# A change to a kernel

A Trainium2 kernel in Tile for eight cores. Each change is traced through the code before it is run; then its result is given, and at the end why.

## The inputs

From the reference program:

~~~python
kernel_name = 'mk_metaformer_d1_conv_nhwc256_r2_977fab'
~~~

The reference program's inputs, by name, type and shape, before any split over the cores:

~~~text
x: bfloat16 [4, 32, 32, 128]
L0_conv_w_offset: bfloat16 [3, 3, 128, 27]
L0_conv_b_offset: bfloat16 [27]
L0_conv_filt: bfloat16 [128, 128, 3, 3]
L0_ffn_gate_w: bfloat16 [128, 8]
L0_ffn_gate_b: bfloat16 [8]
L0_ffn_W1: bfloat16 [8, 128, 256]
L0_ffn_b1: bfloat16 [8, 256]
L0_ffn_W2: bfloat16 [8, 256, 128]
L0_ffn_b2: bfloat16 [8, 128]
~~~

## The kernel

This version passes the check below.

~~~python
import numpy as np
import concourse.bass as bass
from concourse import mybir
F32 = mybir.dt.float32
BF16 = mybir.dt.bfloat16
F16 = mybir.dt.float16
ALU = mybir.AluOpType
ACT = mybir.ActivationFunctionType
CORES = 8
TILES = 4
CHUNKS = 6
E = 8
def input_shard_spec():
    return {"x": (("core_a", "core_b"), None, None, None)}
def kernel(tc, ins, outs):
    nc = tc.nc
    out = outs[0]
    x = ins["x"].rearrange("b h w c -> (b h w) c")
    p = np.arange(128)
    a, w = p // 32, p % 32
    base = np.zeros((128, 27), np.float32)
    base[:, 0:9] = (a + 2)[:, None]
    base[:, 9:18] = w[:, None] + (np.arange(9) % 3)[None, :] - 1
    tie = np.tile(-1e-6 * np.arange(8, dtype=np.float32), (128, 1))
    const_np = np.concatenate(
        [
            np.eye(128, dtype=np.float32),
            base,
            np.tile(np.arange(32, dtype=np.float32), (128, 1)),
            tie,
            a[:, None],
            a[:, None] + 4,
            np.ones((128, 1)),
        ],
        axis=1,
    ).astype(np.float32)
    const_dram = nc.inline_tensor(np.ascontiguousarray(const_np), name="const_tab")
    flags_np = np.full((2, CHUNKS + 1), 1e-6, np.float32)
    flags_np[1, CHUNKS] = 16
    flags_np[0, CHUNKS] = 0
    flags_np[0, 0] = 3e38
    flags_np[1, CHUNKS - 1] = 3e38
    flags_dram = nc.inline_tensor(flags_np, name="flag_tab")
    zeros_dram = nc.inline_tensor(np.zeros((1, 1024), np.float32), name="zero_tab")
    with (
        tc.sbuf_pool(name="cst", bufs=1) as cst,
        tc.sbuf_pool(name="wk", bufs=2) as wk,
        tc.sbuf_pool(name="big", bufs=1) as big,
        tc.psum_pool(name="pA", bufs=1) as pA,
        tc.psum_pool(name="pB", bufs=5) as pB,
        tc.psum_pool(name="pO", bufs=2) as pO,
        tc.manual_schedule(),
    ):
        nc.scalar.preload_act_table(ACT.Gelu)
        pid = nc.sync.partition_id()
        half = pid % 2
        xl = big.tile([128, CHUNKS, 128], BF16, name="xl")
        flags = cst.tile([128, CHUNKS + 1], F32, name="flags")
        cf = cst.tile([128, 198], F32, name="cf")
        woff = cst.tile([128, 9, 27], BF16, name="woff")
        boff = cst.tile([128, 27], BF16, name="boff")
        filt = cst.tile([128, 1152], BF16, name="filt")
        gw = cst.tile([128, 8], BF16, name="gw")
        gbb = cst.tile([128, 8], BF16, name="gbb")
        gwb = cst.tile([128, 8], BF16, name="gwb")
        w1b = cst.tile([128, 8, 256], BF16, name="w1b")
        b2p = cst.tile([128, 128], BF16, name="b2p")
        w1 = cst.tile([128, 8, 256], BF16, name="w1")
        w2 = cst.tile([128, 8, 2, 128], BF16, name="w2")
        warm = cst.tile([128, 512], BF16, name="warm")
        nc.vector.memset(warm[:], 0.5)
        for i in range(15):
            pw = pB.tile([128, 512], F32, name="pw", tag="B")
            nc.tensor.matmul(pw[:], lhsT=warm[:, 0:128], rhs=warm[:], start=True, stop=True)
        nc.scalar.dma_start(out=cf[:], in_=const_dram[:, :])
        nc.sync.dma_start(
            out=xl[:, 1:5, :], in_=x[bass.ds(half * 512, 512), :].rearrange("(j p) c -> p j c", p=128)
        )
        nc.sync.dma_start(
            out=xl[:, 0:6:5, :],
            in_=x[bass.ds(half * 384, 640), :].rearrange("(g p) c -> p g c", p=128)[:, 0:5:4, :],
        )
        nc.sync.dma_start(out=flags[:], in_=flags_dram[bass.ds(half, 1), :].broadcast_to([128, CHUNKS + 1]))
        nc.scalar.dma_start(out=woff[:], in_=ins["L0_conv_w_offset"].rearrange("i j c o -> c (i j) o"))
        nc.scalar.dma_start(
            out=boff[:], in_=ins["L0_conv_b_offset"].rearrange("(a o) -> a o", a=1).broadcast_to([128, 27])
        )
        nc.sync.dma_start(out=filt[:], in_=ins["L0_conv_filt"].rearrange("f c i j -> f (c i j)"))
        nc.sync.dma_start(out=w1[:], in_=ins["L0_ffn_W1"].rearrange("e d h -> d e h"))
        nc.sync.dma_start(
            out=w1b[:],
            in_=ins["L0_ffn_W1"][:, 0:1, :].rearrange("e a h -> a e h").broadcast_to([128, 8, 256]),
        )
        nc.sync.dma_start(out=w1[0:1], in_=ins["L0_ffn_b1"].rearrange("(a e) h -> a e h", a=1))
        nc.sync.dma_start(
            out=w1b[0:1].rearrange("a e h -> a (e h)"), in_=zeros_dram[:, :].bitcast(BF16)
        )
        nc.sync.dma_start(out=gw[:], in_=ins["L0_ffn_gate_w"][:, :])
        nc.sync.dma_start(out=gwb[:], in_=ins["L0_ffn_gate_w"][0:1, :].broadcast_to([128, 8]))
        nc.sync.dma_start(
            out=gbb[:], in_=ins["L0_ffn_gate_b"].rearrange("(a o) -> a o", a=1).broadcast_to([128, 8])
        )
        nc.gpsimd.memset(b2p[:], 0.0)
        nc.sync.dma_start(out=b2p[0:8, :], in_=ins["L0_ffn_b2"][:, :])
        nc.sync.dma_start(out=w2[:], in_=ins["L0_ffn_W2"].rearrange("e (k h) d -> h e k d", k=2))
        ident = cst.tile([128, 128], F16, name="ident")
        identb = cst.tile([128, 128], BF16, name="identb")
        basec = cst.tile([128, 27], F32, name="basec")
        mhalf = cst.tile([128, 8], F32, name="mhalf")
        iota = cf[:, 155:187]
        lo_y, hi_y, ones = cf[:, 195:196], cf[:, 196:197], cf[:, 197:198]
        xT = [big.tile([128, CHUNKS, 4, 32], F16, name=f"xT{i}") for i in range(3)]
        xTr = [v[:].rearrange("c j r w -> c (j r) w") for v in xT]
        Z = [[big.tile([128, 3, 128], F16, name=f"Z{ki}_{j}") for j in range(5)] for ki in range(3)]
        filtT = cst.tile([128, 9, 128], F16, name="filtT")
        offA = big.tile([128, TILES, 27], F32, name="offA")
        off = [offA[:, t] for t in range(TILES)]
        mkA = big.tile([128, TILES, 9], F32, name="mkA")
        okA = big.tile([128, TILES, 9], F32, name="okA")
        tres = [big.tile([128, 2, 128], F32, name=f"tres{q}") for q in range(2)]
        xn2T = [big.tile([128, 2, 128], F16, name=f"xn2T{q}") for q in range(2)]
        xn2s = [big.tile([128, 128], F16, name=f"xn2_{t}") for t in range(TILES)]
        cwp = [big.tile([128, 2, 128], F16, name=f"cwp{q}") for q in range(2)]
        cws = [big.tile([128, 2, 8], F32, name=f"cw{q}") for q in range(2)]
        w1c = cst.tile([128, 8, 256], F16, name="w1c")
        gwc = cst.tile([128, 8], F16, name="gwc")
        gbt = cst.tile([128, 8], F32, name="gbt")
        nc.gpsimd.memset(mhalf[:], -0.5)
        nc.gpsimd.memset(xTr[0][:, :, 0:1], 0.0)
        nc.gpsimd.memset(xTr[2][:, :, 31:32], 0.0)
        nc.vector.tensor_copy(ident[:], cf[:, 0:128])
        nc.gpsimd.tensor_copy(identb[:], cf[:, 0:128])
        nc.gpsimd.tensor_tensor(basec[:], cf[:, 128:155], boff[:], ALU.add)
        GROUPS = [slice(1, 3), slice(3, 5), slice(0, 6, 5)]
        mv = [big.tile([128, 2, 2], F32, name=f"mv{g}") for g in range(3)]
        rs = [big.tile([128, 2], F32, name=f"rs{g}") for g in range(3)]
        nm = [big.tile([128, 2], F32, name=f"nm{g}") for g in range(3)]
        xn = [big.tile([128, 2, 128], F16, name=f"xn{g}") for g in range(3)]
        pxs = [None] * 3
        def ln_stats(g):
            xg = xl[:, GROUPS[g], :]
            st = wk.tile([128, 2, 6], F32, name="st")
            for i in range(2):
                nc.vector.bn_stats(st[:, i, :], xg[:, i, :])
            for i in range(2):
                nc.vector.bn_aggr(mv[g][:, i, :], st[:, i, :])
            if g < 2:
                nc.vector.tensor_scalar_add(rs[g][:], mv[g][:, :, 1], 1e-6)
            else:
                nc.vector.tensor_tensor(rs[g][:], mv[g][:, :, 1], flags[:, 0:6:5], ALU.add)
            nc.gpsimd.tensor_tensor(rs[g][:], rs[g][:], mhalf[:, 0:2], ALU.pow)
        def ln_norm(g):
            xg = xl[:, GROUPS[g], :]
            nc.vector.scalar_tensor_tensor(nm[g][:], mv[g][:, :, 0], -1.0, rs[g][:], ALU.mult, ALU.mult)
            px = pB.tile([128, 2, 4, 32], F16, name="px", tag="B")
            nc.scalar.activation(xn[g][:, 1, :], xg[:, 1, :], ACT.Identity, bias=nm[g][:, 1:2], scale=rs[g][:, 1:2])
            nc.vector.tensor_scalar(xn[g][:, 0, :], xg[:, 0, :], rs[g][:, 0:1], nm[g][:, 0:1], ALU.mult, ALU.add)
            for i in range(2):
                nc.tensor.transpose(px[:, i].rearrange("c r w -> c (r w)"), xn[g][:, i, :], ident[:])
            pxs[g] = px
        def ln_copy(g):
            px, sl = pxs[g], GROUPS[g]
            nc.scalar.copy(xT[1][:, sl], px[:])
            nc.vector.tensor_copy(xT[0][:, sl, :, 1:32], px[:, :, :, 0:31])
            nc.vector.tensor_copy(xT[2][:, sl, :, 0:31], px[:, :, :, 1:32])
        def filt_transposes():
            fv = filt[:].rearrange("f (c k) -> f k c", k=9)
            for g in range(3):
                pt = pB.tile([128, 3, 128], BF16, name="pt", tag="B")
                for k in range(3):
                    nc.tensor.transpose(pt[:, k, :], fv[:, 3 * g + k, :], identb[:])
                eng = nc.scalar.copy if g != 1 else nc.vector.tensor_copy
                eng(filtT[:, 3 * g : 3 * g + 3, :], pt[:])
        def make_off(t):
            po = pO.tile([128, 27], F32, name="po", tag="O")
            for k in range(9):
                ki, kj = divmod(k, 3)
                r = 4 * t + 3 + ki
                nc.tensor.matmul(
                    po[:],
                    lhsT=xTr[kj][:, r : r + 4, :].rearrange("c r w -> c (r w)"),
                    rhs=woff[:, k, :],
                    start=(k == 0),
                    stop=(k == 8),
                )
            nc.vector.tensor_add(off[t], po[:], basec[:])
            nc.scalar.activation(mkA[:, t], off[t][:, 18:27], ACT.Tanh, scale=0.5)
            nc.vector.tensor_scalar(okA[:, t], off[t][:, 0:9], lo_y, None, ALU.is_ge)
            nc.vector.scalar_tensor_tensor(okA[:, t], off[t][:, 0:9], hi_y, okA[:, t], ALU.is_le, ALU.mult)
        def make_z(j, ki):
            pz = pB.tile([128, 3, 128], F32, name="pz", tag="B")
            r = 4 * j + 1 + ki
            nc.tensor.matmul(
                pz[:],
                lhsT=xTr[1][:, r : r + 4, :].rearrange("c r w -> c (r w)"),
                rhs=filtT[:, 3 * ki : 3 * ki + 3, :],
                start=True,
                stop=True,
            )
            nc.scalar.copy(Z[ki][j][:], pz[:])
        hxs, hys, dds, mks = {}, {}, {}, {}
        def hat_dist(t, eng):
            dd = wk.tile([128, 9, 40], F32, name="dd")
            eng.tensor_tensor(
                dd[:, :, 0:32],
                off[t][:, 9:18].unsqueeze(2).to_broadcast([128, 9, 32]),
                iota.unsqueeze(1).to_broadcast([128, 9, 32]),
                ALU.subtract,
            )
            eng.tensor_tensor(
                dd[:, :, 32:40],
                off[t][:, 0:9].unsqueeze(2).to_broadcast([128, 9, 8]),
                iota[:, 0:8].unsqueeze(1).to_broadcast([128, 9, 8]),
                ALU.subtract,
            )
            nc.scalar.activation(dd[:], dd[:], ACT.Abs)
            nc.gpsimd.tensor_scalar(mkA[:, t], mkA[:, t], 0.5, 0.5, ALU.mult, ALU.add)
            mk = wk.tile([128, 9], F32, name="mk")
            nc.gpsimd.tensor_tensor(mk[:], mkA[:, t], okA[:, t], ALU.mult)
            dds[t], mks[t] = dd, mk
        def hat_weights(t):
            hh = wk.tile([128, 9, 40], F16, name="hh")
            nc.vector.tensor_scalar(hh[:], dds[t][:], 1.0, -1.0, ALU.min, ALU.add)
            hy = wk.tile([128, 9, 8, 2], F16, name="hy")
            nc.vector.tensor_tensor(
                hy[:],
                hh[:, :, 32:40].unsqueeze(3).to_broadcast([128, 9, 8, 2]),
                mks[t][:].unsqueeze(2).unsqueeze(3).to_broadcast([128, 9, 8, 2]),
                ALU.mult,
            )
            hxs[t], hys[t] = hh, hy
        SEQ = [1, 0, 2, 3]
        STEPS = [(t, ki) for t in SEQ for ki in range(3)]
        STs, pss, Ss, pcs = {}, {}, {}, {}
        def products(t, ki):
            hh, hy = hxs[t], hys[t]
            ST = wk.tile([128, 3, 8, 16, 2], F16, name="ST", bufs=4)
            for kj in (2, 0, 1):
                k = 3 * ki + kj
                eng = nc.gpsimd if kj == 2 and ki < 2 else nc.vector
                eng.tensor_tensor(
                    ST[:, kj],
                    hy[:, k].unsqueeze(2).to_broadcast([128, 8, 16, 2]),
                    hh[:, k, 0:32].rearrange("p (a b) -> p a b", b=2).unsqueeze(1).to_broadcast([128, 8, 16, 2]),
                    ALU.mult,
                )
            STs[t, ki] = ST
        def transposes(t, ki):
            ps = pB.tile([128, 3, 2, 128], F16, name="ps", tag="B")
            for kj in range(3):
                for ch in range(2):
                    nc.tensor.transpose(
                        ps[:, kj, ch, :],
                        STs[t, ki][:, kj, 4 * ch : 4 * ch + 4].rearrange("p a b c -> p (a b c)"),
                        ident[:],
                    )
            s = wk.tile([128, 3, 2, 128], F16, name="S", bufs=4)
            if ki == 0:
                nc.scalar.copy(s[:], ps[:])
            else:
                nc.vector.tensor_copy(s[:], ps[:])
            Ss[t, ki] = s
        def gather(t, ki):
            if ki == 0:
                pcs[t] = pO.tile([128, 128], F32, name="pc", tag="O")
            for kj in range(3):
                for ch in range(2):
                    nc.tensor.matmul(
                        pcs[t][:],
                        lhsT=Ss[t, ki][:, kj, ch, :],
                        rhs=Z[ki][t + ch][:, kj, :],
                        start=(ki == 0 and kj == 0 and ch == 0),
                        stop=(ki == 2 and kj == 2 and ch == 1),
                    )
        ln2 = {}
        def residual(t):
            q, i = divmod(t, 2)
            nc.vector.tensor_add(tres[q][:, i, :], pcs[t][:], xl[:, 1 + t, :])
        def ln2_stats(t):
            q, i = divmod(t, 2)
            tr = tres[q][:, i, :]
            st2 = wk.tile([128, 6], F32, name="st2")
            mv2 = wk.tile([128, 2], F32, name="mv2")
            nc.vector.bn_stats(st2[:], tr)
            nc.vector.bn_aggr(mv2[:], st2[:])
            rs2 = wk.tile([128, 1], F32, name="rs2")
            nc.vector.tensor_scalar_add(rs2[:], mv2[:, 1:2], 1e-5)
            nc.gpsimd.tensor_tensor(rs2[:], rs2[:], mhalf[:, 0:1], ALU.pow)
            ln2[t] = (mv2, rs2)
        def ln2_norm(t):
            q, i = divmod(t, 2)
            mv2, rs2 = ln2[t]
            nm2 = wk.tile([128, 1], F32, name="nm2")
            nc.vector.scalar_tensor_tensor(nm2[:], mv2[:, 0:1], -1.0, rs2[:], ALU.mult, ALU.mult)
            nc.vector.tensor_scalar(
                xn2s[t][:, 1:128], tres[q][:, i, 1:128], rs2[:], nm2[:], ALU.mult, ALU.add
            )
        def ln2_transpose(t):
            q, i = divmod(t, 2)
            pt2 = pA.tile([128, 128], F16, name="pt2", tag="A")
            nc.tensor.transpose(pt2[:], xn2s[t][:], ident[:])
            nc.scalar.copy(xn2T[q][:, i, :], pt2[:])
        gts = {}
        def gate_a(q):
            pg = pA.tile([128, 2, 8], F32, name="pg", tag="A")
            for i in range(2):
                nc.tensor.matmul(pg[:, i, :], lhsT=xn2T[q][:, i, :], rhs=gwc[:], start=True, stop=True)
            lg = wk.tile([128, 2, 8], F32, name="lg")
            nc.vector.tensor_tensor(lg[:], pg[:], gbt[:].unsqueeze(1).to_broadcast([128, 2, 8]), ALU.add)
            m8 = wk.tile([128, 2, 8], F32, name="m8")
            for i in range(2):
                nc.vector.max(m8[:, i, :], lg[:, i, :])
            z = wk.tile([128, 2, 8], F32, name="z")
            nc.vector.tensor_tensor(z[:], lg[:], m8[:, :, 0:1].to_broadcast([128, 2, 8]), ALU.subtract)
            th = wk.tile([128, 2, 8], F32, name="th")
            nc.scalar.activation(th[:], z[:], ACT.Tanh, scale=0.5)
            gts[q] = (lg, m8, th)
        def gate_b(q):
            lg, m8, th = gts[q]
            den = wk.tile([128, 2, 8], F32, name="den")
            nc.vector.tensor_scalar(den[:], th[:], -1.0, 1.0, ALU.mult, ALU.add)
            nc.vector.reciprocal(den[:], den[:])
            ex = wk.tile([128, 2, 8], F32, name="ex")
            nc.vector.scalar_tensor_tensor(ex[:], th[:], 1.0, den[:], ALU.add, ALU.mult)
            sm = wk.tile([128, 2], F32, name="sm")
            nc.vector.reduce_sum(sm[:], ex[:], axis=mybir.AxisListType.X)
            nc.vector.reciprocal(sm[:], sm[:])
            sel = wk.tile([128, 2, 8], F32, name="sel")
            for i in range(2):
                nc.vector.tensor_scalar(
                    sel[:, i, :], lg[:, i, :], m8[:, i, 1:2], sm[:, i : i + 1], ALU.is_ge, ALU.mult
                )
            nc.vector.tensor_mul(cws[q][:], sel[:], ex[:])
            nc.gpsimd.tensor_copy(cwp[q][:, :, 0:8], cws[q][:])
        def expert_bias(q):
            pct = pA.tile([128, 2, 128], F16, name="pct", tag="A")
            for i in range(2):
                nc.tensor.transpose(pct[:, i, :], cwp[q][:, i, :], ident[:])
            cwT = wk.tile([128, 2, 128], F16, name="cwT")
            nc.vector.tensor_copy(cwT[:], pct[:])
            pb = pA.tile([128, 2, 128], F32, name="pb", tag="A")
            for i in range(2):
                nc.tensor.matmul(pb[:, i, :], lhsT=cwT[:, i, :], rhs=b2p[:], start=True, stop=True)
            nc.vector.tensor_add(tres[q][:], tres[q][:], pb[:])
        hs = {}
        def ffn_up(q, e):
            ph = pB.tile([128, 2, 256], F32, name="ph", tag="B")
            for kc in range(2):
                nc.tensor.matmul(
                    ph[:, kc, :],
                    lhsT=w1c[:, e, 128 * kc : 128 * kc + 128],
                    rhs=xn2T[q][:].rearrange("d t p -> d (t p)"),
                    start=True,
                    stop=True,
                )
            h = wk.tile([128, 2, 256], BF16, name="h", bufs=6)
            nc.scalar.activation(h[:], ph[:], ACT.Gelu)
            hs[q, e] = h
        mines = [big.tile([128, 2, 128], BF16, name=f"mine{q}") for q in range(2)]
        pys = {}
        def ffn_down(q, g):
            py = pO.tile([128, 2, 2, 128], F32, name="py", tag="O")
            for i in range(2):
                for j in range(2):
                    e = 2 * g + j
                    for kc in range(2):
                        nc.tensor.matmul(
                            py[:, i, j, :],
                            lhsT=hs[q, e][:, kc, 128 * i : 128 * i + 128],
                            rhs=w2[:, e, kc, :],
                            start=(kc == 0),
                            stop=(kc == 1),
                        )
            pys[q, g] = py
        def ffn_sum(q, g):
            for i in range(2):
                for j in range(2):
                    e = 2 * g + j
                    acc = tres[q][:, i, :]
                    dst = mines[q][:, i, :] if e == E - 1 else acc
                    nc.vector.scalar_tensor_tensor(
                        dst, pys[q, g][:, i, j, :], cws[q][:, i, e : e + 1], acc, ALU.mult, ALU.add
                    )
        ov = out.rearrange("b h w c -> (b h w) c").rearrange("(r t p) c -> p t r c", r=8, t=TILES, p=128)
        def send(ts, src):
            n = 128 * len(ts)
            every = big.tile([128, CORES, n], BF16, name=f"every{ts[0]}")
            with tc.collective(replica_groups=[list(range(8))], shared_outs=[every[:]], sems=1) as cc:
                (recv,) = cc.sems
                inc = cc.remote_dma_broadcast_einops(
                    every[:], src, remote_sem=recv, repeat="R p f -> S p R f"
                )
                cc.wait_inc(recv, inc, acquire=[every[:]])
            for i, t in enumerate(ts):
                eng = nc.sync if i == 0 else nc.scalar
                eng.dma_start(out=ov[:, t], in_=every[:, :, 128 * i : 128 * i + 128])
        def far_samples():
            bad = big.tile([128, TILES, 9], F32, name="bad")
            nc.vector.tensor_mul(bad[:], mkA[:], okA[:])
            nc.vector.tensor_sub(bad[:], mkA[:], bad[:])
            ya = big.tile([128, TILES, 9], F32, name="ya")
            for t in range(TILES):
                for ki in range(3):
                    nc.vector.tensor_scalar(
                        ya[:, t, 3 * ki : 3 * ki + 3],
                        off[t][:, 3 * ki : 3 * ki + 3],
                        flags[:, CHUNKS : CHUNKS + 1],
                        float(ki - 3 + 4 * t),
                        ALU.add,
                        ALU.add,
                    )
            hxa = big.tile([128, TILES, 9, 32], F16, name="hxa")
            for t in range(TILES):
                dx = wk.tile([128, 9, 32], F32, name="dx")
                nc.vector.tensor_tensor(
                    dx[:],
                    off[t][:, 9:18].unsqueeze(2).to_broadcast([128, 9, 32]),
                    iota.unsqueeze(1).to_broadcast([128, 9, 32]),
                    ALU.subtract,
                )
                nc.scalar.activation(dx[:], dx[:], ACT.Abs)
                nc.vector.tensor_scalar(hxa[:, t], dx[:], 1.0, -1.0, ALU.min, ALU.add)
            with tc.For_i(0, 8) as c:
                xc = wk.tile([128, 128], BF16, name="xc")
                nc.sync.dma_start(out=xc[:], in_=x[bass.ds(c * 128, 128), :])
                stc = wk.tile([128, 6], F32, name="stc")
                mvc = wk.tile([128, 2], F32, name="mvc")
                nc.vector.bn_stats(stc[:], xc[:])
                nc.vector.bn_aggr(mvc[:], stc[:])
                rsc = wk.tile([128, 1], F32, name="rsc")
                nc.vector.tensor_scalar_add(rsc[:], mvc[:, 1:2], 1e-6)
                nc.gpsimd.tensor_tensor(rsc[:], rsc[:], mhalf[:, 0:1], ALU.pow)
                nmc = wk.tile([128, 1], F32, name="nmc")
                nc.vector.scalar_tensor_tensor(nmc[:], mvc[:, 0:1], -1.0, rsc[:], ALU.mult, ALU.mult)
                xnc = wk.tile([128, 128], F16, name="xnc")
                nc.vector.tensor_scalar(xnc[:], xc[:], rsc[:], nmc[:], ALU.mult, ALU.add)
                pxc = pA.tile([128, 128], F16, name="pxc", tag="A")
                nc.tensor.transpose(pxc[:], xnc[:], ident[:])
                xcT = wk.tile([128, 128], F16, name="xcT")
                nc.vector.tensor_copy(xcT[:], pxc[:])
                zc = wk.tile([128, 9, 128], F16, name="zc")
                for ki in range(3):
                    pz = pB.tile([128, 3, 128], F32, name="pzc", tag="B")
                    nc.tensor.matmul(
                        pz[:], lhsT=xcT[:], rhs=filtT[:, 3 * ki : 3 * ki + 3, :], start=True, stop=True
                    )
                    nc.scalar.copy(zc[:, 3 * ki : 3 * ki + 3, :], pz[:])
                for t in range(TILES):
                    dy = wk.tile([128, 9, 4], F32, name="dy")
                    nc.vector.tensor_tensor(
                        dy[:],
                        ya[:, t].unsqueeze(2).to_broadcast([128, 9, 4]),
                        iota[:, 0:4].unsqueeze(1).to_broadcast([128, 9, 4]),
                        ALU.subtract,
                    )
                    nc.scalar.activation(dy[:], dy[:], ACT.Abs)
                    nc.vector.tensor_scalar(dy[:], dy[:], 1.0, -1.0, ALU.min, ALU.add)
                    hyc = wk.tile([128, 9, 4], F16, name="hyc")
                    nc.vector.tensor_tensor(
                        hyc[:], dy[:], bad[:, t].unsqueeze(2).to_broadcast([128, 9, 4]), ALU.mult
                    )
                    pf = pO.tile([128, 128], F32, name="pf", tag="O")
                    for ki in range(3):
                        SF = wk.tile([128, 3, 4, 32], F16, name="SF")
                        for kj in range(3):
                            k = 3 * ki + kj
                            nc.vector.tensor_tensor(
                                SF[:, kj],
                                hyc[:, k].unsqueeze(2).to_broadcast([128, 4, 32]),
                                hxa[:, t, k].unsqueeze(1).to_broadcast([128, 4, 32]),
                                ALU.mult,
                            )
                        psf = pB.tile([128, 3, 128], F16, name="psf", tag="B")
                        for kj in range(3):
                            nc.tensor.transpose(
                                psf[:, kj, :], SF[:, kj].rearrange("p a b -> p (a b)"), ident[:]
                            )
                        sf = wk.tile([128, 3, 128], F16, name="sf")
                        nc.scalar.copy(sf[:], psf[:])
                        for kj in range(3):
                            k = 3 * ki + kj
                            nc.tensor.matmul(
                                pf[:], lhsT=sf[:, kj, :], rhs=zc[:, k, :], start=(k == 0), stop=(k == 8)
                            )
                    tr = tres[t // 2][:, t % 2, :]
                    nc.vector.tensor_add(tr, tr, pf[:])
                nc.vector.tensor_scalar_add(ya[:], ya[:], -4.0)
        ln_stats(0)
        ln_stats(1)
        ln_norm(0)
        ln_copy(0)
        ln_stats(2)
        filt_transposes()
        ln_norm(1)
        ln_copy(1)
        make_off(1)
        hat_dist(1, nc.vector)
        ln_norm(2)
        ln_copy(2)
        for ki in range(3):
            make_z(1, ki)
        hat_weights(1)
        for ki in range(3):
            make_z(2, ki)
        products(1, 0)
        make_off(0)
        def ffn_consts():
            nc.gpsimd.tensor_tensor(gbt[:], cf[:, 187:195], gbb[:], ALU.add)
            nc.gpsimd.tensor_tensor(gwc[:], gw[:], gwb[:], ALU.subtract)
            for t in range(TILES):
                nc.gpsimd.memset(xn2s[t][:, 0:1], 1.0)
            for q in range(2):
                nc.gpsimd.memset(cwp[q][:], 0.0)
        def make_w1c(e, eng):
            eng.tensor_tensor(w1c[:, e, :], w1[:, e, :], w1b[:, e, :], ALU.subtract)
        cnt = cst.tile([128, 1], F32, name="cnt")
        near = cst.tile([1, 1], mybir.dt.int32, name="near")
        def count_near():
            nc.vector.reduce_sum(cnt[:], okA[:].rearrange("p t k -> p (t k)"), axis=mybir.AxisListType.X)
            pn = pA.tile([1, 1], F32, name="pn", tag="A")
            nc.tensor.matmul(pn[:], lhsT=cnt[:], rhs=ones, start=True, stop=True)
            nc.vector.tensor_copy(near[:], pn[:])
        for g, (t, ki) in enumerate(STEPS):
            idx = g // 3
            nxt = SEQ[idx + 1] if idx < 3 else None
            prv = SEQ[idx - 1] if idx else None
            if g + 1 < len(STEPS):
                products(*STEPS[g + 1])
            transposes(t, ki)
            if g:
                gather(*STEPS[g - 1])
            zj = {0: 0, 1: 3, 2: 4}.get(idx)
            if zj is not None:
                make_z(zj, ki)
            if ki == 0:
                if nxt is not None:
                    hat_dist(nxt, nc.gpsimd)
                if prv is not None:
                    residual(prv)
                    ln2_stats(prv)
            if ki == 1:
                if nxt is not None:
                    hat_weights(nxt)
                if prv is not None:
                    ln2_norm(prv)
                    ln2_transpose(prv)
            if g == 0:
                make_off(2)
            if g == 1:
                make_off(3)
            if g == 2:
                ffn_consts()
                count_near()
            if idx in (1, 2):
                for e in {0: (0, 1), 1: (2, 3), 2: ()}[ki] if idx == 1 else {0: (4, 5), 1: (6, 7), 2: ()}[ki]:
                    make_w1c(e, nc.gpsimd if e % 2 else nc.vector)
            if g == 9:
                gate_a(0)
            if g == 10:
                gate_b(0)
        gather(*STEPS[-1])
        residual(3)
        inside = nc.values_load(near[:], min_val=0, max_val=128 * 9 * TILES)
        with tc.If(inside < 128 * 9 * TILES):
            far_samples()
            for t in (0, 1, 2):
                ln2_stats(t)
                ln2_norm(t)
                ln2_transpose(t)
            gate_a(0)
            gate_b(0)
        ln2_stats(3)
        ffn_up(0, 0)
        ffn_up(0, 1)
        expert_bias(0)
        ln2_norm(3)
        ln2_transpose(3)
        for q in range(2):
            for g in range(4):
                for e in (2 * g + 2, 2 * g + 3):
                    if e < E:
                        ffn_up(q, e)
                    elif q == 0:
                        ffn_up(1, e - E)
                if q == 0 and g == 0:
                    gate_a(1)
                ffn_down(q, g)
                ffn_sum(q, g)
                if q == 0 and g == 0:
                    gate_b(1)
                if q == 0 and g == 2:
                    expert_bias(1)
            if q == 0:
                send([0, 1], mines[0][:].rearrange("p t d -> p (t d)"))
        for i in range(2):
            send([2 + i], mines[1][:, i, :])
~~~

## The check

Each version is built for the chip and then run in the instruction-level simulator with its race detector on. The run must end, and the outputs must be finite and agree with the reference within bounds. A version can fail by a data race, a semaphore race, a deadlock, NaN or inf, wrong values, a read of memory that it has not written, or a refusal by the build. The simulator fills memory that was never written with NaN and refuses most reads of bytes that still belong to an earlier tile. Tile gives a tile its slot at its first write; tiles of one tag take their slots in the order in which the code first writes them, while other ready work may be reordered; a deadlock over slots is found when the kernel is built. The race detector takes semaphore waits and drains, with what follows from them, as order. Queue order serves between TensorE's matmuls and transposes, except in the row-tile case below; on another engine it does not order a compute instruction's write after an earlier compute instruction's read, whatever the distance. It also counts as data races, when nothing orders them, two engines on one PSUM bank and 32-partition quadrant, reads included; two matmuls from different row tiles of one tiling mode into one bank and quadrant; and two Pool instructions in which different Q7 cores both read or both write the same 16 partitions, the cores being counted from each operand's start partition. A wait on an engine's compute instruction covers its earlier compute instructions. Most reads of SBUF or PSUM bytes last written under another tensor's name are refused, padding included.

## Change 1, to the kernel above

~~~diff
--- before.py
+++ after.py
@@ -69,7 +69,7 @@
         w2 = cst.tile([128, 8, 2, 128], BF16, name="w2")
         warm = cst.tile([128, 512], BF16, name="warm")
         nc.vector.memset(warm[:], 0.5)
-        for i in range(15):
+        for i in range(16):
             pw = pB.tile([128, 512], F32, name="pw", tag="B")
             nc.tensor.matmul(pw[:], lhsT=warm[:, 0:128], rhs=warm[:], start=True, stop=True)
         nc.scalar.dma_start(out=cf[:], in_=const_dram[:, :])
@@ -86,10 +86,10 @@
             out=boff[:], in_=ins["L0_conv_b_offset"].rearrange("(a o) -> a o", a=1).broadcast_to([128, 27])
         )
         nc.sync.dma_start(out=filt[:], in_=ins["L0_conv_filt"].rearrange("f c i j -> f (c i j)"))
-        nc.sync.dma_start(out=w1[:], in_=ins["L0_ffn_W1"].rearrange("e d h -> d e h"))
+        nc.sync.dma_start(out=w1[1:128], in_=ins["L0_ffn_W1"][:, 1:128, :].rearrange("e d h -> d e h"))
         nc.sync.dma_start(
-            out=w1b[:],
-            in_=ins["L0_ffn_W1"][:, 0:1, :].rearrange("e a h -> a e h").broadcast_to([128, 8, 256]),
+            out=w1b[1:128],
+            in_=ins["L0_ffn_W1"][:, 0:1, :].rearrange("e a h -> a e h").broadcast_to([127, 8, 256]),
         )
         nc.sync.dma_start(out=w1[0:1], in_=ins["L0_ffn_b1"].rearrange("(a e) h -> a e h", a=1))
         nc.sync.dma_start(
@@ -149,28 +149,31 @@
             else:
                 nc.vector.tensor_tensor(rs[g][:], mv[g][:, :, 1], flags[:, 0:6:5], ALU.add)
             nc.gpsimd.tensor_tensor(rs[g][:], rs[g][:], mhalf[:, 0:2], ALU.pow)
-        def ln_norm(g):
+        def ln_norm(g, eng):
             xg = xl[:, GROUPS[g], :]
             nc.vector.scalar_tensor_tensor(nm[g][:], mv[g][:, :, 0], -1.0, rs[g][:], ALU.mult, ALU.mult)
             px = pB.tile([128, 2, 4, 32], F16, name="px", tag="B")
-            nc.scalar.activation(xn[g][:, 1, :], xg[:, 1, :], ACT.Identity, bias=nm[g][:, 1:2], scale=rs[g][:, 1:2])
-            nc.vector.tensor_scalar(xn[g][:, 0, :], xg[:, 0, :], rs[g][:, 0:1], nm[g][:, 0:1], ALU.mult, ALU.add)
+            for i in range(2):
+                sc, bi = rs[g][:, i : i + 1], nm[g][:, i : i + 1]
+                if eng is nc.scalar and i == 1:
+                    nc.scalar.activation(xn[g][:, i, :], xg[:, i, :], ACT.Identity, bias=bi, scale=sc)
+                else:
+                    nc.vector.tensor_scalar(xn[g][:, i, :], xg[:, i, :], sc, bi, ALU.mult, ALU.add)
             for i in range(2):
                 nc.tensor.transpose(px[:, i].rearrange("c r w -> c (r w)"), xn[g][:, i, :], ident[:])
             pxs[g] = px
-        def ln_copy(g):
+        def ln_copy(g, copy):
             px, sl = pxs[g], GROUPS[g]
-            nc.scalar.copy(xT[1][:, sl], px[:])
-            nc.vector.tensor_copy(xT[0][:, sl, :, 1:32], px[:, :, :, 0:31])
-            nc.vector.tensor_copy(xT[2][:, sl, :, 0:31], px[:, :, :, 1:32])
+            copy(xT[0][:, sl, :, 1:32], px[:, :, :, 0:31])
+            copy(xT[1][:, sl], px[:])
+            copy(xT[2][:, sl, :, 0:31], px[:, :, :, 1:32])
         def filt_transposes():
             fv = filt[:].rearrange("f (c k) -> f k c", k=9)
             for g in range(3):
                 pt = pB.tile([128, 3, 128], BF16, name="pt", tag="B")
                 for k in range(3):
                     nc.tensor.transpose(pt[:, k, :], fv[:, 3 * g + k, :], identb[:])
-                eng = nc.scalar.copy if g != 1 else nc.vector.tensor_copy
-                eng(filtT[:, 3 * g : 3 * g + 3, :], pt[:])
+                nc.scalar.copy(filtT[:, 3 * g : 3 * g + 3, :], pt[:])
         def make_off(t):
             po = pO.tile([128, 27], F32, name="po", tag="O")
             for k in range(9):
@@ -185,6 +188,7 @@
                 )
             nc.vector.tensor_add(off[t], po[:], basec[:])
             nc.scalar.activation(mkA[:, t], off[t][:, 18:27], ACT.Tanh, scale=0.5)
+        def near_mask(t):
             nc.vector.tensor_scalar(okA[:, t], off[t][:, 0:9], lo_y, None, ALU.is_ge)
             nc.vector.scalar_tensor_tensor(okA[:, t], off[t][:, 0:9], hi_y, okA[:, t], ALU.is_le, ALU.mult)
         def make_z(j, ki):
@@ -198,46 +202,46 @@
                 stop=True,
             )
             nc.scalar.copy(Z[ki][j][:], pz[:])
-        hxs, hys, dds, mks = {}, {}, {}, {}
-        def hat_dist(t, eng):
-            dd = wk.tile([128, 9, 40], F32, name="dd")
+        dds = [big.tile([128, 9, 40], F32, name=f"dd{i}") for i in range(2)]
+        mks = [big.tile([128, 9], F32, name=f"mk{i}") for i in range(2)]
+        hhs = [big.tile([128, 9, 40], F16, name=f"hh{i}") for i in range(2)]
+        hys = [big.tile([128, 9, 8, 2], F16, name=f"hy{i}") for i in range(2)]
+        def hat_dist(t, eng, ks=slice(0, 9)):
+            dd, mk, n = dds[t % 2][:, ks], mks[t % 2], ks.stop - ks.start
             eng.tensor_tensor(
                 dd[:, :, 0:32],
-                off[t][:, 9:18].unsqueeze(2).to_broadcast([128, 9, 32]),
-                iota.unsqueeze(1).to_broadcast([128, 9, 32]),
+                off[t][:, 9:18][:, ks].unsqueeze(2).to_broadcast([128, n, 32]),
+                iota.unsqueeze(1).to_broadcast([128, n, 32]),
                 ALU.subtract,
             )
             eng.tensor_tensor(
                 dd[:, :, 32:40],
-                off[t][:, 0:9].unsqueeze(2).to_broadcast([128, 9, 8]),
-                iota[:, 0:8].unsqueeze(1).to_broadcast([128, 9, 8]),
+                off[t][:, 0:9][:, ks].unsqueeze(2).to_broadcast([128, n, 8]),
+                iota[:, 0:8].unsqueeze(1).to_broadcast([128, n, 8]),
                 ALU.subtract,
             )
-            nc.scalar.activation(dd[:], dd[:], ACT.Abs)
-            nc.gpsimd.tensor_scalar(mkA[:, t], mkA[:, t], 0.5, 0.5, ALU.mult, ALU.add)
-            mk = wk.tile([128, 9], F32, name="mk")
-            nc.gpsimd.tensor_tensor(mk[:], mkA[:, t], okA[:, t], ALU.mult)
-            dds[t], mks[t] = dd, mk
-        def hat_weights(t):
-            hh = wk.tile([128, 9, 40], F16, name="hh")
-            nc.vector.tensor_scalar(hh[:], dds[t][:], 1.0, -1.0, ALU.min, ALU.add)
-            hy = wk.tile([128, 9, 8, 2], F16, name="hy")
+            nc.scalar.activation(dd, dd, ACT.Abs)
+            if ks.start == 0:
+                nc.gpsimd.tensor_scalar(mkA[:, t], mkA[:, t], 0.5, 0.5, ALU.mult, ALU.add)
+                nc.gpsimd.tensor_tensor(mk[:], mkA[:, t], okA[:, t], ALU.mult)
+        def hat_weights(t, ks=slice(0, 9)):
+            hh, hy, n = hhs[t % 2][:, ks], hys[t % 2][:, ks], ks.stop - ks.start
+            nc.vector.tensor_scalar(hh, dds[t % 2][:, ks], 1.0, -1.0, ALU.min, ALU.add)
             nc.vector.tensor_tensor(
-                hy[:],
-                hh[:, :, 32:40].unsqueeze(3).to_broadcast([128, 9, 8, 2]),
-                mks[t][:].unsqueeze(2).unsqueeze(3).to_broadcast([128, 9, 8, 2]),
+                hy,
+                hh[:, :, 32:40].unsqueeze(3).to_broadcast([128, n, 8, 2]),
+                mks[t % 2][:, ks].unsqueeze(2).unsqueeze(3).to_broadcast([128, n, 8, 2]),
                 ALU.mult,
             )
-            hxs[t], hys[t] = hh, hy
         SEQ = [1, 0, 2, 3]
         STEPS = [(t, ki) for t in SEQ for ki in range(3)]
         STs, pss, Ss, pcs = {}, {}, {}, {}
         def products(t, ki):
-            hh, hy = hxs[t], hys[t]
+            hh, hy = hhs[t % 2], hys[t % 2]
             ST = wk.tile([128, 3, 8, 16, 2], F16, name="ST", bufs=4)
             for kj in (2, 0, 1):
                 k = 3 * ki + kj
-                eng = nc.gpsimd if kj == 2 and ki < 2 else nc.vector
+                eng = nc.gpsimd if kj == 2 and ki < 2 and (t, ki) != STEPS[0] else nc.vector
                 eng.tensor_tensor(
                     ST[:, kj],
                     hy[:, k].unsqueeze(2).to_broadcast([128, 8, 16, 2]),
@@ -373,8 +377,8 @@
                         )
             pys[q, g] = py
         def ffn_sum(q, g):
-            for i in range(2):
-                for j in range(2):
+            for j in range(2):
+                for i in range(2):
                     e = 2 * g + j
                     acc = tres[q][:, i, :]
                     dst = mines[q][:, i, :] if e == E - 1 else acc
@@ -392,8 +396,7 @@
                 )
                 cc.wait_inc(recv, inc, acquire=[every[:]])
             for i, t in enumerate(ts):
-                eng = nc.sync if i == 0 else nc.scalar
-                eng.dma_start(out=ov[:, t], in_=every[:, :, 128 * i : 128 * i + 128])
+                nc.sync.dma_start(out=ov[:, t], in_=every[:, :, 128 * i : 128 * i + 128])
         def far_samples():
             bad = big.tile([128, TILES, 9], F32, name="bad")
             nc.vector.tensor_mul(bad[:], mkA[:], okA[:])
@@ -487,23 +490,26 @@
                 nc.vector.tensor_scalar_add(ya[:], ya[:], -4.0)
         ln_stats(0)
         ln_stats(1)
-        ln_norm(0)
-        ln_copy(0)
+        filt_transposes()
+        ln_norm(0, nc.scalar)
+        ln_copy(0, nc.scalar.copy)
         ln_stats(2)
-        filt_transposes()
-        ln_norm(1)
-        ln_copy(1)
+        ln_norm(1, nc.vector)
+        ln_copy(1, nc.vector.tensor_copy)
+        ln_norm(2, nc.scalar)
         make_off(1)
-        hat_dist(1, nc.vector)
-        ln_norm(2)
-        ln_copy(2)
+        hat_dist(1, nc.vector, slice(0, 3))
+        near_mask(1)
+        hat_weights(1, slice(0, 3))
+        products(1, 0)
+        hat_dist(1, nc.vector, slice(3, 9))
+        ln_copy(2, nc.scalar.copy)
         for ki in range(3):
             make_z(1, ki)
-        hat_weights(1)
-        for ki in range(3):
             make_z(2, ki)
-        products(1, 0)
+        hat_weights(1, slice(3, 9))
         make_off(0)
+        near_mask(0)
         def ffn_consts():
             nc.gpsimd.tensor_tensor(gbt[:], cf[:, 187:195], gbb[:], ALU.add)
             nc.gpsimd.tensor_tensor(gwc[:], gw[:], gwb[:], ALU.subtract)
@@ -532,32 +538,28 @@
             zj = {0: 0, 1: 3, 2: 4}.get(idx)
             if zj is not None:
                 make_z(zj, ki)
-            if ki == 0:
-                if nxt is not None:
+            if nxt is not None:
+                if ki == 0:
                     hat_dist(nxt, nc.gpsimd)
-                if prv is not None:
+                if ki == 1:
+                    hat_weights(nxt)
+            if prv is not None:
+                if ki == 1:
                     residual(prv)
                     ln2_stats(prv)
-            if ki == 1:
-                if nxt is not None:
-                    hat_weights(nxt)
-                if prv is not None:
+                if ki == 2:
                     ln2_norm(prv)
                     ln2_transpose(prv)
-            if g == 0:
-                make_off(2)
-            if g == 1:
-                make_off(3)
+            if g < 2:
+                make_off(2 + g)
+                near_mask(2 + g)
             if g == 2:
                 ffn_consts()
                 count_near()
-            if idx in (1, 2):
-                for e in {0: (0, 1), 1: (2, 3), 2: ()}[ki] if idx == 1 else {0: (4, 5), 1: (6, 7), 2: ()}[ki]:
-                    make_w1c(e, nc.gpsimd if e % 2 else nc.vector)
-            if g == 9:
+            if 1 <= g <= 8:
+                make_w1c(g - 1, nc.vector)
+            if g == 10:
                 gate_a(0)
-            if g == 10:
-                gate_b(0)
         gather(*STEPS[-1])
         residual(3)
         inside = nc.values_load(near[:], min_val=0, max_val=128 * 9 * TILES)
@@ -568,11 +570,10 @@
                 ln2_norm(t)
                 ln2_transpose(t)
             gate_a(0)
-            gate_b(0)
         ln2_stats(3)
         ffn_up(0, 0)
         ffn_up(0, 1)
-        expert_bias(0)
+        gate_b(0)
         ln2_norm(3)
         ln2_transpose(3)
         for q in range(2):
@@ -582,14 +583,14 @@
                         ffn_up(q, e)
                     elif q == 0:
                         ffn_up(1, e - E)
-                if q == 0 and g == 0:
-                    gate_a(1)
                 ffn_down(q, g)
                 ffn_sum(q, g)
-                if q == 0 and g == 0:
+                if g == 0:
+                    expert_bias(q)
+                if q == 0 and g == 1:
+                    gate_a(1)
+                if q == 0 and g == 2:
                     gate_b(1)
-                if q == 0 and g == 2:
-                    expert_bias(1)
             if q == 0:
                 send([0, 1], mines[0][:].rearrange("p t d -> p (t d)"))
         for i in range(2):
~~~

### Trace

1. The diff, hunk by hunk.
 - Warm-up: 16 matmuls instead of 15, tag "B" of `pB`.
 - Weights: `w1` and `w1b` are loaded on partitions 1 to 127 only; partition 0 comes from the unchanged DMAs.
 - `ln_norm(g, eng)` and `ln_copy(g, copy)` choose engines; `filt_transposes` copies only on ScalarE.
 - `make_off` loses the two `okA` writes, which move to a new `near_mask(t)`.
 - `dd`, `mk`, `hh`, `hy` become pairs in `big`, indexed `t % 2`; `hat_dist` and `hat_weights` take a tap slice `ks`.
 - `products`: the first step runs entirely on VectorE.
 - `ffn_sum` swaps its loops; `send` stores only on the sync queue.
 - Prologue: reordered, with taps 0:3 of t=1 processed before taps 3:9.
 - Step loop: residual, LN2 and `w1c` move; `gate_a(0)` goes to g=10 and `gate_b(0)` leaves the loop.
 - Tail: `gate_b(0)` leaves the `tc.If` body and follows it; `expert_bias`, `gate_a(1)` and `gate_b(1)` move.

2. Warm-up. Sixteen first writes on five slots make the last `pw` number 15, on slot 0 if counted in rotation. Each tile is written once and never read, so its slot becomes free after its matmul. No wait is added that depends on a later instruction. Closed.

3. Weight loads. Does any byte of `w1` or `w1b` lose its writer? `w1[1:128]` takes source rows 1:128, shape [127, 8, 256] on both sides. `w1[0:1]` still comes from `ins["L0_ffn_b1"]`. `w1b[1:128]` takes a [127, 8, 256] broadcast, and `w1b[0:1]` comes from `zeros_dram[:, :].bitcast(BF16)`, 2048 values. All 128 partitions are written before `make_w1c`. The 127-partition DMA may use fewer engines by the Trainium skill's "DMA: Bandwidth & Descriptors", which costs speed and leaves the result alone. Closed.

4. `ln_norm` and `ln_copy`. For g=0 and g=2, ScalarE does i=1 and VectorE does i=0; for g=1 VectorE does both. The expressions are the same scale and bias. `ln_copy` writes `xT[0][..., 1:32]`, all of `xT[1]`, and `xT[2][..., 0:31]`; the edge columns come from the two GpSimd memsets. PSUM is read by ScalarE or VectorE, both legal. `pxs[2]` is filled by `ln_norm(2, nc.scalar)` and consumed by the later `ln_copy(2, ...)`; between them only `pO` tiles are opened by `make_off(1)`, and `products` opens no PSUM. Closed.

5. Does `make_off(1)` have its rows before `ln_copy(2)`? r runs from 4*1+3 = 7 to 9, and each read covers rows r to r+3, so 7 to 12. Row group j covers 4j to 4j+3: groups 1 to 3, which are in `GROUPS[0]` (1, 2) and `GROUPS[1]` (3, 4). Both were copied. Closed. `make_off(0)` needs rows 3 to 8, thus group 0, and it follows `ln_copy(2)`.

6. `okA`. Who writes `okA[:, 1]` before its first read? The prologue order is:
 `make_off(1)`, `hat_dist(1, nc.vector, slice(0, 3))`, `near_mask(1)`, `hat_weights(1, slice(0, 3))`.
 `make_off(1)` now ends at `nc.scalar.activation(mkA[:, t], off[t][:, 18:27], ACT.Tanh, scale=0.5)`; it no longer touches `okA`.
 `hat_dist` with `ks.start == 0` runs `nc.gpsimd.tensor_tensor(mk[:], mkA[:, t], okA[:, t], ALU.mult)` with t=1.
 The only writers of `okA` are the two VectorE instructions in `near_mask`, and the first call to it anywhere is `near_mask(1)`, one line later.

7. Can anything rescue that read? `okA = big.tile([128, TILES, 9], F32, name="okA")` has no memset. Dependencies come from the traced order, so the multiply is an earlier reader and `near_mask(1)` a later writer; the write must wait for the read. The tile has not even had its first write, so it has no slot of its own at that point. The second call, `hat_dist(1, nc.vector, slice(3, 9))`, has `ks.start == 3` and does not redo the multiply. So `mks[1]` for t=1 rests on nine values per partition that nothing has written. They feed `hys[1]` through `hat_weights`, then every product of t=1. This is a fault on every core and every schedule.

8. The other t values. t=0: `near_mask(0)` stands before the loop and `hat_dist(0)` is at g=0. t=2: mask at g=0, distance at g=3. t=3: mask at g=1, distance at g=6. `count_near` at g=2 follows all four masks. Only t=1 is affected.

9. Two-deep buffers by parity. The sequence 1, 0, 2, 3 uses indices 1, 0, 0, 1, so t=0 and t=2 share. `hat_weights(2)` at g=4 overwrites `hhs[0]` and `hys[0]`; the last reader, `products(0, 2)`, is STEPS[5], issued at the start of g=4, ahead of it. `hat_dist(2)` at g=3 overwrites `dds[0]` and `mks[0]`, last read by `hat_weights(0)` at g=1. Tile orders each write after those readers. Also `products(1, 0)` reads k = 0 to 2 only, which `hat_weights(1, slice(0, 3))` wrote; `products(1, 1)` comes after slice 3:9. Closed.

10. `gate_b(0)` after the `If`. Which tiles does it read? `gate_a(0)` at g=10 stores `gts[0] = (lg, m8, th)`. Tracing the `If` body calls `gate_a(0)` again and replaces `gts[0]` with tiles written only inside the branch. The call after the branch unpacks these. When `inside` equals 4608 the branch is skipped, and `lg`, `m8`, `th` of that second call were never written under those names. Previously `gate_b(0)` was inside the branch, and what followed read the fixed `cws` and `cwp`. This is a second read of unwritten tiles, on the path where all samples are near.

11. The rest, briefly. `expert_bias(0)` follows `gate_b(0)`, and `expert_bias(1)` at q=1, g=0 follows `gate_b(1)` at q=0, g=2. It adds into `tres[q]` after `ffn_sum(q, 0)` and before the e=7 result goes to `mines`, so the sum is kept. Residual of t=1 at g=4 follows its last gather at g=3. `make_w1c` covers e = 0 to 7 at g = 1 to 8, after the loads; `gwc` and `gbt` come at g=2. `ffn_sum` keeps j order per i, so `acc` is complete when e=7 is written to `mines`. The stores in `send` only move to another queue.

12. Weighing. The read of `okA[:, 1]` ahead of `near_mask(1)` is met first, in the prologue, and holds on every schedule and input. The stale handles of `gate_b(0)` come later and depend on the branch. Both are reads of tiles nothing has written; NaN from the fill would be only the consequence. The forecast is a failure by a read of unwritten memory.

Verdict before the run: it reads memory that it has not written, or goes out of bounds (chance of passing: 2 in 100).

### Result

The version read memory that it had not written, or went out of bounds.

~~~text
concourse.bass_interp.WorkerFailure: Worker process crashed during simulation: 1 (exit code 1), 2 (exit code 1), 3 (exit code 1), 4 (exit code 1), 5 (exit code 1), 6 (exit code 1), 7 (exit code 1), 8 (exit code 1)
Worker 1 raised RuntimeError: Attempt to read data for sbuf tensor okA_206 (id: 45) accessed memory that's uninitialized
(The other workers' errors are in this exception's `raised`, and on stderr.)
~~~

## Why change 1 failed

Another version passed the same check. Against the failing version (the hunks that bear on the fault; one other is left out):

~~~diff
--- before.py
+++ after.py
@@ -221,23 +223,22 @@
                 ALU.subtract,
             )
             nc.scalar.activation(dd, dd, ACT.Abs)
-            if ks.start == 0:
-                nc.gpsimd.tensor_scalar(mkA[:, t], mkA[:, t], 0.5, 0.5, ALU.mult, ALU.add)
-                nc.gpsimd.tensor_tensor(mk[:], mkA[:, t], okA[:, t], ALU.mult)
+        def hat_mask(t):
+            nc.gpsimd.tensor_scalar(mkA[:, t], mkA[:, t], 0.5, 0.5, ALU.mult, ALU.add)
+            nc.gpsimd.tensor_tensor(mks[SLOT[t]][:], mkA[:, t], okA[:, t], ALU.mult)
         def hat_weights(t, ks=slice(0, 9)):
-            hh, hy, n = hhs[t % 2][:, ks], hys[t % 2][:, ks], ks.stop - ks.start
-            nc.vector.tensor_scalar(hh, dds[t % 2][:, ks], 1.0, -1.0, ALU.min, ALU.add)
+            hh, hy, n = hhs[SLOT[t]][:, ks], hys[SLOT[t]][:, ks], ks.stop - ks.start
+            nc.vector.tensor_scalar(hh, dds[SLOT[t]][:, ks], 1.0, -1.0, ALU.min, ALU.add)
             nc.vector.tensor_tensor(
                 hy,
                 hh[:, :, 32:40].unsqueeze(3).to_broadcast([128, n, 8, 2]),
-                mks[t % 2][:, ks].unsqueeze(2).unsqueeze(3).to_broadcast([128, n, 8, 2]),
+                mks[SLOT[t]][:, ks].unsqueeze(2).unsqueeze(3).to_broadcast([128, n, 8, 2]),
                 ALU.mult,
             )
-        SEQ = [1, 0, 2, 3]
         STEPS = [(t, ki) for t in SEQ for ki in range(3)]
         STs, pss, Ss, pcs = {}, {}, {}, {}
         def products(t, ki):
-            hh, hy = hhs[t % 2], hys[t % 2]
+            hh, hy = hhs[SLOT[t]], hys[SLOT[t]]
             ST = wk.tile([128, 3, 8, 16, 2], F16, name="ST", bufs=4)
             for kj in (2, 0, 1):
                 k = 3 * ki + kj
@@ -304,23 +305,22 @@
             pt2 = pA.tile([128, 128], F16, name="pt2", tag="A")
             nc.tensor.transpose(pt2[:], xn2s[t][:], ident[:])
             nc.scalar.copy(xn2T[q][:, i, :], pt2[:])
-        gts = {}
+        lgs = [big.tile([128, 2, 8], F32, name=f"lg{q}") for q in range(2)]
+        m8s = [big.tile([128, 2, 8], F32, name=f"m8{q}") for q in range(2)]
+        ths = [big.tile([128, 2, 8], F32, name=f"th{q}") for q in range(2)]
         def gate_a(q):
             pg = pA.tile([128, 2, 8], F32, name="pg", tag="A")
             for i in range(2):
                 nc.tensor.matmul(pg[:, i, :], lhsT=xn2T[q][:, i, :], rhs=gwc[:], start=True, stop=True)
-            lg = wk.tile([128, 2, 8], F32, name="lg")
+            lg, m8, th = lgs[q], m8s[q], ths[q]
             nc.vector.tensor_tensor(lg[:], pg[:], gbt[:].unsqueeze(1).to_broadcast([128, 2, 8]), ALU.add)
-            m8 = wk.tile([128, 2, 8], F32, name="m8")
             for i in range(2):
                 nc.vector.max(m8[:, i, :], lg[:, i, :])
             z = wk.tile([128, 2, 8], F32, name="z")
             nc.vector.tensor_tensor(z[:], lg[:], m8[:, :, 0:1].to_broadcast([128, 2, 8]), ALU.subtract)
-            th = wk.tile([128, 2, 8], F32, name="th")
             nc.scalar.activation(th[:], z[:], ACT.Tanh, scale=0.5)
-            gts[q] = (lg, m8, th)
         def gate_b(q):
-            lg, m8, th = gts[q]
+            lg, m8, th = lgs[q], m8s[q], ths[q]
             den = wk.tile([128, 2, 8], F32, name="den")
             nc.vector.tensor_scalar(den[:], th[:], -1.0, 1.0, ALU.mult, ALU.add)
             nc.vector.reciprocal(den[:], den[:])
@@ -500,6 +500,7 @@
         make_off(1)
         hat_dist(1, nc.vector, slice(0, 3))
         near_mask(1)
+        hat_mask(1)
         hat_weights(1, slice(0, 3))
         products(1, 0)
         hat_dist(1, nc.vector, slice(3, 9))
@@ -541,6 +542,7 @@
             if nxt is not None:
                 if ki == 0:
                     hat_dist(nxt, nc.gpsimd)
+                    hat_mask(nxt)
                 if ki == 1:
                     hat_weights(nxt)
             if prv is not None:
~~~

`make_off(1)` no longer writes `okA[:, 1]`; those two VectorE instructions moved to `near_mask`. The prologue then calls `hat_dist(1, nc.vector, slice(0, 3))` before `near_mask(1)`. Since `ks.start == 0`, `hat_dist` issues `nc.gpsimd.tensor_tensor(mk[:], mkA[:, t], okA[:, t], ALU.mult)`, and no earlier line writes any part of `okA`. Tile takes dependencies from the traced order, so `near_mask(1)` becomes a later writer behind this read. The message names an uninitialized read of `okA_206`; it does not name the instruction, but this is the only read of `okA` traced before its first write.

The deciding rule, that a read of never-written memory fails, comes from the check and the message; the order comes from the code. In the starting kernel `make_off` itself wrote `okA[:, t]` ahead of `hat_dist`.

The repair takes the two GpSimd instructions out into `hat_mask` and calls `hat_mask(1)` after `near_mask(1)`; inside the loop `hat_mask(nxt)` follows `hat_dist`. That is a cure: the mask is now computed before it is multiplied. A chip would be harmed too: `mks[1]` would carry leftover SBUF bytes into every product of t=1, and the late mask would never reach it.

The trace in hindsight. Steps 6 and 7 decided it: the multiply reads `okA[:, 1]`, `near_mask(1)` comes one line later, and the slice 3:9 call does not redo the multiply. Recounted: rows 7 to 12 for `make_off(1)`, masks of t = 2 and 3 at g = 0 and 1, their distances at g = 3 and 6.

Step 10's second fault, the handles in `gts[0]` replaced while tracing the `If` body, was not reached and is not run. The passing version lacks it: `lgs`, `m8s` and `ths` are fixed tiles that both calls of `gate_a(0)` write. The message settles only the `okA` read.

To carry over. When a helper's writes are split into a new function, check at each call site that the new call stands before the first traced reader, including readers inside other helpers. Where a call moves out of a `tc.If` body, check which tiles its Python handles name on the path that skips the branch.
